# A change to a kernel

A Trainium2 kernel in Tile. Each change is traced through the code before it is run; then its result is given, and at the end why.

## The inputs

From the reference program:

~~~python
kernel_name = 'mk_macaron_d1_jaxref_r2_6da5e8'
~~~

The reference program's inputs, by name, type and shape:

~~~text
L0_attn_x: float32 [8, 1024, 512]
L0_attn_Wq: float32 [512, 512]
L0_attn_bq: float32 [512]
L0_attn_Wk: float32 [512, 512]
L0_attn_bk: float32 [512]
L0_attn_Wv: float32 [512, 512]
L0_attn_bv: float32 [512]
L0_attn_Wo: float32 [512, 512]
L0_attn_bo: float32 [512]
L0_ffn_w_router: float32 [512, 32]
L0_ffn_w_gate: float32 [32, 512, 512]
L0_ffn_w_up: float32 [32, 512, 512]
L0_ffn_w_down: float32 [32, 512, 512]
~~~

## The kernel

This version passes the check below.

~~~python
import math
from contextlib import ExitStack
import numpy as np
import concourse.bass as bass
import concourse.tile as tile
from concourse import mybir
from concourse._compat import with_exitstack
from concourse.bass_types import dram_disjoint_views
from concourse.masks import make_identity, make_upper_triangular
F32 = mybir.dt.float32
I32 = mybir.dt.int32
BF16 = mybir.dt.bfloat16
AF = mybir.ActivationFunctionType
ALU = mybir.AluOpType
AX = mybir.AxisListType
PSUM = bass.MemoryType.PSUM
DRAM = bass.MemoryType.DRAM
P = 128
NHEAD = 16
HD = 32
EPS = 1e-5
CAPACITY_FACTOR = 1.25
G = 8
WAIT, PE, DVE = "wait", "pe", "dve"
def at_once(steps):
    while True:
        try:
            next(steps)
        except StopIteration as end:
            return end.value
class Block:
    def __init__(self, nc, tc, T, D, E, F):
        self.nc, self.tc = nc, tc
        self.T, self.D, self.E, self.F = T, D, E, F
        self.NT, self.KD, self.KF = T // P, D // P, F // P
        self.C = int(math.ceil(CAPACITY_FACTOR * T / E))
        self.NB = -(-self.C // P)
        self.last = self.C - (self.NB - 1) * P
        assert E * self.NB <= P and self.last * 2 == P and D % 2 == 0
        self.NS = self.NB * E * P
    def constants(self, pool, w_router):
        nc = self.nc
        self.ident = pool.tile([P, P], F32, name="ident")
        make_identity(nc, self.ident)
        self.before = pool.tile([P, P], F32, name="before")
        make_upper_triangular(nc, self.before, val=1.0, diag=False)
        self.ones = pool.tile([P, P], F32, name="ones")
        nc.vector.memset(self.ones, 1.0)
        self.rev = pool.tile([P, G, self.E], F32, name="rev")
        nc.gpsimd.iota(
            self.rev, pattern=[[0, G], [-1, self.E]], base=self.E, channel_multiplier=0,
            allow_small_or_imprecise_dtypes=True,
        )
        self.token = pool.tile([P, self.NT], F32, name="token")
        nc.gpsimd.iota(
            self.token, pattern=[[P, self.NT]], base=0, channel_multiplier=1,
            allow_small_or_imprecise_dtypes=True,
        )
        self.w_router = pool.tile([P, self.KD, self.E], F32, name="w_router")
        nc.sync.dma_start(self.w_router, w_router.rearrange("(k p) e -> p k e", p=P))
        self.fold = pool.tile([P, self.E], F32, name="fold")
        nc.vector.tensor_copy(self.fold, self.ident[:, 0 : self.E])
        for k in range(1, P // self.E):
            nc.vector.tensor_tensor(
                self.fold, self.fold, self.ident[:, k * self.E : (k + 1) * self.E], ALU.add
            )
        self.power = pool.tile([P, G], F32, name="power")
        nc.vector.memset(self.power, -0.5)
    def stats(self, pool, mv, x):
        st = pool.tile([P, 6], F32, tag="bnst", bufs=4, name="st")
        self.nc.vector.bn_stats(st, x)
        self.nc.vector.bn_aggr(mv, st)
    def normalizing(self, pool, mv):
        nc, G = self.nc, mv.shape[1]
        r, n, r2, n2 = (
            pool.tile([P, G], F32, tag=name, name=name) for name in ("rstd", "nmr", "r2", "n2")
        )
        nc.vector.tensor_scalar(r, mv[:, :, 1], EPS, None, ALU.add)
        nc.gpsimd.tensor_tensor(r, r, self.power[:, 0:G], ALU.pow)
        nc.vector.scalar_tensor_tensor(n, mv[:, :, 0], -1.0, r, ALU.mult, ALU.mult)
        nc.vector.tensor_scalar(r2, r, 0.5, 1.0, ALU.mult, ALU.add)
        nc.vector.tensor_scalar(n2, n, 0.5, None, ALU.mult)
        return r, n, r2, n2
    def normalize(self, h, x, by, j):
        r, n, _, _ = by
        self.nc.scalar.activation(
            h, x, AF.Identity, bias=n[:, j : j + 1], scale=r[:, j : j + 1]
        )
    def rest(self, out, x, by, j, at=slice(0, P)):
        _, _, r2, n2 = by
        self.nc.vector.tensor_scalar(
            out, x, r2[at, j : j + 1], n2[at, j : j + 1], ALU.mult, ALU.add
        )
    def transposed(self, psum, tag, out, x):
        tp = psum.tile([P, self.KD, P], F32, tag=tag, name="tp")
        for k in range(self.KD):
            self.nc.tensor.transpose(tp[:, k, :], x[:, k * P : (k + 1) * P], self.ident)
        self.nc.scalar.copy(out, tp)
    def logits(self, hs, lg, pool, psum, tag, bufs=2):
        nc, E, KD = self.nc, self.E, self.KD
        xT = pool.tile([P, KD, 4 * P], F32, tag="xT", bufs=bufs, name="xT")
        for j, h in enumerate(hs):
            yield PE, 0.6
            self.transposed(psum, tag, xT[:, :, j * P : (j + 1) * P], h)
        yield WAIT, 1
        yield PE, 1.1
        pl = psum.tile([P, 4 * P], F32, tag=tag, name="pl")
        for k in range(KD):
            nc.tensor.matmul(
                pl[k * E : (k + 1) * E, :], self.w_router[:, k, :], xT[:, k, :],
                start=True, stop=True,
            )
        parts = pool.tile([P, 4 * P], F32, tag="parts", bufs=1, name="parts")
        nc.scalar.copy(parts, pl)
        yield WAIT, 1
        yield PE, 1.8
        lp = psum.tile([P, 4, E], F32, tag=tag, name="lp")
        for j in range(4):
            nc.tensor.matmul(
                lp[:, j, :], parts[:, j * P : (j + 1) * P], self.fold, start=True, stop=True
            )
        nc.vector.tensor_copy(lg, lp)
    def route(self, t0, lg, pool, psum, tag, carry, table):
        nc, E, C, G = self.nc, self.E, self.C, lg.shape[1]
        rev = self.rev[:, 0:G, :]
        def wide(name):
            return pool.tile([P, G, E], F32, tag=name, bufs=1, name=name)
        def narrow(name, dtype=F32):
            return pool.tile([P, G], dtype, tag=name, bufs=2, name=name)
        def over_e(x):
            return x.unsqueeze(2).to_broadcast([P, G, E])
        token = self.token[:, t0 : t0 + G]
        ex, oh = wide("ex"), wide("oh")
        mx, se, m = narrow("mx"), narrow("se"), narrow("m")
        row = pool.tile([P, G, 2], F32, tag="row", name="row")
        yield DVE, 1.5
        nc.vector.tensor_reduce(mx, lg, AX.X, ALU.max)
        nc.vector.tensor_tensor(ex, lg, over_e(mx), ALU.subtract)
        nc.scalar.activation(ex, ex, AF.Exp)
        nc.vector.tensor_tensor(lg, lg, over_e(mx), ALU.is_equal)
        nc.vector.tensor_tensor(lg, lg, rev, ALU.mult)
        yield DVE, 1.6
        nc.vector.tensor_reduce(m, lg, AX.X, ALU.max)
        nc.vector.tensor_tensor(oh, rev, over_e(m), ALU.is_equal)
        run = pool.tile([P, G + 1, E], F32, tag="run", bufs=2, name="run")
        nc.vector.tensor_copy(run[:, 0, :], carry)
        for j in range(G):
            nc.vector.tensor_tensor(run[:, j + 1, :], run[:, j, :], oh[:, j, :], ALU.add)
        yield WAIT, 1
        yield PE, 1.2
        pp = psum.tile([P, G, E], F32, tag=tag, name="pp")
        nc.tensor.matmul(
            pp.rearrange("p g e -> p (g e)"), self.before,
            oh.rearrange("p g e -> p (g e)"), start=True, stop=False,
        )
        nc.tensor.matmul(
            pp.rearrange("p g e -> p (g e)"), self.ones,
            run[:, 0:G, :].rearrange("p g e -> p (g e)"), start=False, stop=True,
        )
        nc.vector.tensor_tensor(lg, pp, oh, ALU.mult)
        yield DVE, 1.2
        nc.vector.tensor_reduce(se, ex, AX.X, ALU.add)
        nc.vector.reciprocal(se, se)
        nc.vector.tensor_scalar(row[:, :, 1], se, 0.5, None, ALU.mult)
        nc.vector.tensor_copy(row[:, :, 0], token)
        pos, ok, s, u = narrow("pos"), narrow("ok"), narrow("s"), narrow("u")
        slot = narrow("slot", I32)
        nc.vector.tensor_reduce(pos, lg, AX.X, ALU.add)
        yield DVE, 2.0
        nc.vector.scalar_tensor_tensor(s, m, float(-P), pos, ALU.mult, ALU.add)
        for i in range(1, self.NB):
            nc.vector.tensor_scalar(
                u, pos, float(i * P), float((E - 1) * P), ALU.is_ge, ALU.mult
            )
            nc.vector.tensor_tensor(s, s, u, ALU.add)
        nc.vector.tensor_scalar(ok, pos, float(C), None, ALU.is_lt)
        nc.vector.tensor_scalar(s, s, float(E * P - self.NS), None, ALU.add)
        nc.vector.tensor_tensor(s, s, token, ALU.subtract)
        nc.vector.tensor_tensor(s, s, ok, ALU.mult)
        nc.vector.tensor_tensor(s, s, token, ALU.add)
        nc.vector.tensor_scalar(slot, s, float(self.NS), None, ALU.add)
        for j in range(G):
            nc.gpsimd.indirect_dma_start(
                out=table[t0 + j],
                out_offset=bass.IndirectOffsetOnAxis(ap=slot[:, j : j + 1], axis=0),
                in_=row[:, j, :],
                in_offset=None,
            )
        return run[:, G, :]
    def experts(self, table, src, dst, w_gate, w_up, w_down):
        nc, tc, C, KD, KF, D, E, T = self.nc, self.tc, self.C, self.KD, self.KF, self.D, self.E, self.T
        NB, n, half = self.NB, self.last, self.D // 2
        parts = [(i, min(P, C - i)) for i in range(0, C, P)]
        wide = dram_disjoint_views(dst, E * NB)
        with (
            tc.tile_pool(name="et", bufs=1) as tp,
            tc.tile_pool(name="ew", bufs=2) as wp,
            tc.tile_pool(name="ea", bufs=2) as ap,
            tc.tile_pool(name="eps", bufs=2, space=PSUM) as ps,
        ):
            R = NB * E
            rows = tp.tile([R, P, 2], F32, name="slots")
            nc.sync.dma_start(rows, table[0 : self.NS, :].rearrange("(r s) c -> r s c", s=P))
            nc.vector.tensor_copy(rows[R - E : R, n:P, :], rows[R - E : R, 0:n, :])
            at = [tp.tile([P, R], F32, name=f"at{i}") for i in range(2)]
            for i in range(2):
                pt = ps.tile([P, R], F32, tag="tp", name="pt")
                nc.tensor.transpose(pt, rows[:, :, i], self.ident[:R, :R])
                nc.vector.tensor_copy(at[i], pt)
            ids, gates = at
            come, go = tp.tile([P, R], I32, name="come"), tp.tile([P, R], I32, name="go")
            nc.vector.tensor_scalar(come, ids, float(T - 1), None, ALU.min)
            nc.vector.tensor_copy(go[:, 0 : R - E], ids[:, 0 : R - E])
            for i in range(2):
                nc.vector.tensor_scalar(
                    go[i * n : (i + 1) * n, R - E : R], ids[i * n : (i + 1) * n, R - E : R],
                    2.0, float(i), ALU.mult, ALU.add,
                )
            for e in range(E):
                wg = wp.tile([P, KD, self.F], F32, tag="wg", name="wg")
                wu = wp.tile([P, KD, self.F], F32, tag="wu", name="wu")
                wd = wp.tile([P, KF, D], F32, tag="wd", name="wd")
                for t, w in ((wg, w_gate), (wu, w_up), (wd, w_down)):
                    nc.sync.dma_start(t, w[e].rearrange("(k p) f -> p k f", p=P))
                x = ap.tile([P, NB, D], F32, tag="x", name="x")
                mv = ap.tile([P, NB, 2], F32, tag="mv", name="mv")
                for i in range(NB):
                    nc.gpsimd.indirect_dma_start(
                        out=x[:, i, :], out_offset=None, in_=src,
                        in_offset=bass.IndirectOffsetOnAxis(
                            ap=come[:, i * E + e : i * E + e + 1], axis=0
                        ),
                    )
                    self.stats(ap, mv[:, i, :], x[:, i, :])
                by = self.normalizing(ap, mv)
                b = ap.tile([P, NB, D], F32, tag="b", name="b")
                for i in range(NB):
                    self.normalize(b[:, i, :], x[:, i, :], by, i)
                    if i < NB - 1:
                        self.rest(x[:, i, :], x[:, i, :], by, i)
                rest = ap.tile([P, half], F32, tag="rest", name="rest")
                for i in range(2):
                    p = slice(i * n, (i + 1) * n)
                    self.rest(
                        rest[p, :], x[p, NB - 1, i * half : (i + 1) * half], by, NB - 1, p
                    )
                bT = ap.tile([P, KD, C], F32, tag="bT", name="bT")
                for k in range(KD):
                    tp_ = ps.tile([P, C], F32, tag="tp", name="tp")
                    for i, (a, m) in enumerate(parts):
                        nc.tensor.transpose(
                            tp_[:, a : a + m], b[:m, i, k * P : (k + 1) * P],
                            self.ident[:m, :m],
                        )
                    nc.vector.tensor_copy(bT[:, k, :], tp_)
                a = ap.tile([P, KF, C], F32, tag="a", name="a")
                for f in range(KF):
                    gp = ps.tile([P, C], F32, tag="gp", name="gp")
                    up = ps.tile([P, C], F32, tag="up", name="up")
                    for acc, w in ((gp, wg), (up, wu)):
                        for k in range(KD):
                            nc.tensor.matmul(
                                acc, w[:, k, f * P : (f + 1) * P], bT[:, k, :],
                                start=(k == 0), stop=(k == KD - 1),
                            )
                    sg = ap.tile([P, C], F32, tag="sg", name="sg")
                    nc.scalar.activation(sg, gp, AF.Silu)
                    nc.vector.tensor_tensor(a[:, f, :], sg, up, ALU.mult)
                for i in range(NB):
                    yp = ps.tile([P, D], F32, tag="yp", name="yp")
                    ys = ap.tile([P, D], F32, tag="ys", bufs=3, name="ys")
                    gate = gates[:, i * E + e : i * E + e + 1]
                    index = go[:, i * E + e : i * E + e + 1]
                    to = wide[e * NB + i]
                    if i < NB - 1:
                        for f in range(KF):
                            nc.tensor.matmul(
                                yp, a[:, f, i * P : (i + 1) * P], wd[:, f, :],
                                start=(f == 0), stop=(f == KF - 1),
                            )
                        nc.vector.scalar_tensor_tensor(
                            ys, yp, gate, x[:, i, :], ALU.mult, ALU.add
                        )
                    else:
                        for f in range(KF):
                            for c in range(2):
                                nc.tensor.matmul(
                                    yp[c * n : (c + 1) * n, 0:half], a[:, f, i * P : C],
                                    wd[:, f, c * half : (c + 1) * half],
                                    start=(f == 0), stop=(f == KF - 1),
                                )
                        ys = ys[:, 0:half]
                        nc.vector.scalar_tensor_tensor(
                            ys, yp[:, 0:half], gate, rest, ALU.mult, ALU.add
                        )
                        to = to.rearrange("t (c d) -> (t c) d", c=2)
                    nc.gpsimd.indirect_dma_start(
                        out=to, out_offset=bass.IndirectOffsetOnAxis(ap=index, axis=0),
                        in_=ys, in_offset=None, bounds_check=to.shape[0] - 1, oob_is_err=False,
                    )
class Attention:
    SLOTS = 16
    def __init__(self, s, L, B, x1, x2, out, table, inverse, zero, weights, biases, cos, sin):
        self.s, self.nc, self.tc = s, s.nc, s.tc
        self.L, self.B, self.LT, self.KD = L, B, L // P, s.KD
        self.x1, self.x2, self.out, self.table, self.carry = x1, x2, out, table, zero
        self.inverse = inverse
        self.done = set()
        self.there = set()
        self.using = False
        self.weights, self.biases, self.cos, self.sin = weights, biases, cos, sin
        self.tasks, self.behind, self.half, self.now = [], [], None, 0
        self.hT, self.w_qk, self.qk, self.v, self.oT = ({} for _ in range(5))
        self.mrow, self.xs, self.mv = ({} for _ in range(3))
    def start(self, task, rank=2):
        entry = [task, None, 0, rank]
        self.tasks.insert(sum(other[3] <= rank for other in self.tasks), entry)
        self.advance(entry)
    def advance(self, entry):
        try:
            kind, n = next(entry[0])
        except StopIteration:
            self.tasks.remove(entry)
            return
        entry[1:3] = (kind, self.now + n) if kind == WAIT else (kind, n)
    def ready(self, kind):
        for entry in self.tasks:
            if entry[1] == kind and (kind != WAIT or entry[2] <= self.now):
                return entry
        return None
    def step(self, budget):
        for entry in list(self.tasks):
            while entry in self.tasks:
                if entry[1] == WAIT and entry[2] <= self.now:
                    self.advance(entry)
                elif entry[1] == DVE and budget > 0:
                    budget -= entry[2]
                    self.advance(entry)
                else:
                    break
    def finish(self):
        while self.tasks:
            self.now += 1
            self.step(100)
            while entry := self.ready(PE):
                self.advance(entry)
    def group(self):
        try:
            next(self.half)
        except StopIteration:
            self.half = None
    def stage(self, tops, sums, fill, begin):
        for i in range(self.SLOTS):
            self.now += 1
            if tops:
                tops[i]()
            for rank, task in begin.get(i, ()):
                self.start(task, rank)
            self.step(2.0)
            if self.half:
                assert i not in fill
                self.group()
            elif i in fill:
                group, whole = fill[i]
                self.half = group()
                self.group()
                if whole:
                    self.group()
            elif entry := self.ready(PE):
                self.advance(entry)
            behind, self.behind = self.behind, []
            if sums:
                sums[i]()
            self.divides = False
            for f in behind:
                f()
            if not self.half and not self.divides and (entry := self.ready(PE)):
                self.advance(entry)
    def run(self):
        nc, tc = self.nc, self.tc
        F, KD = mybir.EngineType, self.KD
        with (
            tc.tile_pool(name="bw", bufs=1) as wp,
            tc.tile_pool(name="b", bufs=2) as pool,
            tc.tile_pool(name="bps", bufs=1, space=PSUM) as psum,
        ):
            self.pool, self.psum = pool, psum
            self.constants(wp)
            with tc.manual_schedule(engines={F.PE, F.Activation, F.DVE, F.Pool}):
                for half in range(2):
                    self.start(self.prepare(0, half, 0))
                    self.finish()
                self.load_qk(0, 0)
                for f in self.project(0, 0):
                    at_once(f())
                    self.now += 1
                    self.step(100)
                self.finish()
                units = [(b, c) for b in range(self.B) for c in range(KD)]
                for i, (b, c) in enumerate(units):
                    self.stage(
                        self.tops(b, c), self.sums(*units[i - 1]) if i else None,
                        self.fill(b, c), self.begin(b, c),
                    )
                self.stage(None, self.sums(*units[-1]), {}, {})
                for f in self.behind:
                    f()
                self.finish()
                b = self.B - 1
                self.load_o()
                for half in range(2):
                    for f in self.output(b, half):
                        at_once(f())
                    self.start(self.finished(b, half))
                    self.finish()
    def begin(self, b, c):
        tasks = {}
        if c == 0:
            tasks[1] = [(0, self.loaded(2))]
        if c == 1:
            tasks[6] = [(0, self.loaded(3))]
            if b + 1 < self.B:
                tasks[8] = [(1, self.prepare(b + 1, 0, 3))]
        if c == 2:
            if b + 1 < self.B:
                tasks[8] = [(1, self.prepare(b + 1, 1, 5))]
            if b > 0:
                tasks[5] = [(2, self.finished(b - 1, 0))]
        if c == 3 and b > 0:
            tasks[15] = [(2, self.finished(b - 1, 1))]
        return tasks
    def fill(self, b, c):
        qk = self.project(*self.following(b, c))
        o = [self.output(b - 1, half) for half in range(2)] if b > 0 else [[], []]
        if c == 0:
            self.v_groups = self.values(b)
        v = self.v_groups
        groups, begins, whole = (
            (qk + v[:5], (0, 1, 3, 5, 7, 9, 11, 13, 15), (0,)),
            (v[5:] + qk + o[0][:2], (1, 2, 4, 6, 8, 9, 11, 13, 15), (1, 8)),
            (o[0][2:] + qk, (1, 3, 5, 7, 9, 11) if o[0] else (5, 7, 9, 11), ()),
            (o[1][:3] + qk + o[1][3:], None, (0,)),
        )[c]
        if c == 3:
            begins = ((0, 1, 3) if o[1] else ()) + ((5, 7, 9, 11) if qk else ()) + (13,)
        return {i: (group, i in whole) for i, group in zip(begins, groups)}
    def following(self, b, c):
        return (b, c + 1) if c + 1 < self.KD else (b + 1, 0)
    def constants(self, wp):
        nc, s, KD, L = self.nc, self.s, self.KD, self.L
        D = s.D
        bq, bk, bv, bo = self.biases
        self.cs = wp.tile([P, L], F32, name="cs")
        self.sn = wp.tile([P, L], F32, name="sn")
        nc.sync.dma_start(self.cs, self.cos)
        nc.sync.dma_start(self.sn, self.sin)
        self.bias = wp.tile([P, 3, KD], F32, name="bias")
        for i, a in enumerate((bq, bk, bv)):
            nc.sync.dma_start(self.bias[:, i, :], a)
        self.scale = 1.0 / math.sqrt(HD)
        nc.vector.tensor_scalar(
            self.bias[:, 0, :], self.bias[:, 0, :], self.scale, None, ALU.mult
        )
        self.ident16 = wp.tile([P, P], BF16, name="ident16")
        nc.vector.tensor_copy(self.ident16, s.ident)
        self.ones16 = wp.tile([P, P], BF16, name="ones16")
        nc.vector.memset(self.ones16, 1.0)
        self.pieces = [wp.tile([P, 4, 4, HD], BF16, name=f"pieces{i}") for i in range(2)]
        for t in self.pieces:
            nc.vector.memset(t, 0.0)
        bo_ = self.pool.tile([P, D], F32, tag="o", bufs=1, name="bo")
        nc.sync.dma_start(bo_, bo.partition_broadcast(P))
        self.load_o()
        pb = self.psum.tile([P, D], F32, tag="m", name="pb")
        for k in range(KD):
            wide = self.pool.tile([P, P], F32, tag="wide", name="wide")
            nc.vector.tensor_copy(wide, self.bias[:, 2, k : k + 1].to_broadcast([P, P]))
            nc.tensor.matmul(
                pb, wide, self.w_vo[:, k, :], start=(k == 0), stop=(k == KD - 1)
            )
        nc.vector.tensor_tensor(bo_, bo_, pb, ALU.add)
        self.bo16 = wp.tile([P, D], BF16, name="bo16")
        nc.vector.memset(self.bo16, 0.0)
        piece = self.pool.tile([P, D], BF16, tag="piece", bufs=1, name="piece")
        for i in range(3):
            nc.vector.tensor_copy(piece, bo_)
            p = slice(i * 32, i * 32 + 1)
            nc.vector.tensor_copy(self.bo16[p, :], piece[p, :])
            nc.vector.tensor_tensor(bo_, bo_, piece, ALU.subtract)
    def load(self, a):
        self.w_vo = self.pool.tile([P, self.KD, self.s.D], F32, tag="wvo", bufs=1, name="wvo")
        self.nc.sync.dma_start(self.w_vo, a.rearrange("(k p) e -> p k e", p=P))
    def load_o(self):
        self.load(self.weights[3])
    def loaded(self, which):
        self.load(self.weights[which])
        yield from ()
    def prepare(self, b, half, later):
        nc, s, pool, D = self.nc, self.s, self.pool, self.s.D
        xs = []
        for j in range(4):
            t = b * self.LT + half * 4 + j
            x = pool.tile([P, D], F32, tag="xt", bufs=4, name="xt")
            nc.sync.dma_start(x, self.x1[t * P : (t + 1) * P, :])
            xs.append(x)
        yield WAIT, 1
        since = self.now
        mv = pool.tile([P, 4, 2], F32, tag="mv", name="mv")
        for j, x in enumerate(xs):
            yield DVE, 0.9
            s.stats(pool, mv[:, j, :], x)
        yield DVE, 0.9
        by = s.normalizing(pool, mv)
        def row(j):
            h = pool.tile([P, D], F32, tag="h", name="h")
            s.normalize(h, xs[j], by, j)
            return h
        yield WAIT, 1
        h = row(0)
        yield WAIT, max(1, later + since - self.now)
        self.hT[b, half] = hT = pool.tile([P, self.KD, 4 * P], F32, tag="hT", bufs=3, name="hT")
        for j in range(4):
            ahead = row(j + 1) if j < 3 else None
            yield PE, 0.6
            s.transposed(self.psum, "m", hT[:, :, j * P : (j + 1) * P], h)
            h = ahead
        self.there.add((b, half))
    def load_qk(self, b, c):
        w = self.pool.tile([P, 2, self.KD, P], F32, tag="wqk", name="wqk")
        for which in range(2):
            self.nc.sync.dma_start(
                w[:, which, :, :],
                self.weights[which][:, c * P : (c + 1) * P].rearrange("(k p) e -> p k e", p=P),
            )
        self.w_qk[b, c] = w
    def project(self, b, c):
        nc, pool, KD = self.nc, self.pool, self.KD
        if b == self.B:
            return []
        self.load_qk(*self.following(b, c))
        w = self.w_qk[b, c]
        self.qk[b, c] = dst = []
        work = []
        for n in range(2):
            for which in range(2):
                def group(n=n, which=which):
                    assert (b, n) in self.there
                    if n == 0:
                        name = "qk"[which]
                        dst.append(pool.tile([P, self.L], F32, tag=name, bufs=3, name=name))
                    acc = self.psum.tile([P, 512], F32, tag="m", name="pq")
                    for k in range(KD):
                        if k == KD // 2:
                            yield
                        nc.tensor.matmul(
                            acc, w[:, which, k, :], self.hT[b, n][:, k, :],
                            start=(k == 0), stop=(k == KD - 1),
                        )
                    self.start(self.rotated(dst[which], which, c, n, acc))
                work.append(group)
        return work
    def rotated(self, dst, which, c, n, acc):
        nc, pool = self.nc, self.pool
        cols = slice(n * 512, (n + 1) * 512)
        raw = pool.tile([P, 512], F32, tag="raw", name="raw")
        rot = pool.tile([P, 512], F32, tag="rot", name="rot")
        nc.scalar.activation(
            raw, acc, AF.Identity, bias=self.bias[:, which, c : c + 1],
            scale=self.scale if which == 0 else 1.0,
        )
        half = HD // 2
        for h in range(P // HD):
            a, m, z = h * HD, h * HD + half, (h + 1) * HD
            nc.sync.dma_start(rot[a:m, :], raw[m:z, :])
            nc.sync.dma_start(rot[m:z, :], raw[a:m, :])
        yield WAIT, 1
        nc.gpsimd.tensor_tensor(raw, raw, self.cs[:, cols], ALU.mult)
        yield WAIT, 1
        yield DVE, 1.4
        nc.vector.tensor_tensor(rot, rot, self.sn[:, cols], ALU.mult)
        nc.vector.tensor_tensor(dst[:, cols], raw, rot, ALU.add)
        self.done.add((c, which, n))
    def values(self, b):
        nc, KD, D, LT = self.nc, self.KD, self.s.D, self.LT
        self.v[b] = {}
        work = []
        for t in range(LT):
            def group(t=t):
                self.v[b][t] = v = self.pool.tile([P, D], F32, tag="v", bufs=12, name="v")
                acc = self.psum.tile([P, D], F32, tag="m", name="pv")
                hT, at = self.hT[b, t // 4], t % 4 * P
                for k in range(KD):
                    if k == KD // 2:
                        yield
                    nc.tensor.matmul(
                        acc, hT[:, k, at : at + P], self.w_vo[:, k, :],
                        start=(k == 0), stop=(k == KD - 1),
                    )
                nc.scalar.copy(v, acc)
            work.append(group)
        return work
    def scores(self, left, right, before=None):
        nc = self.nc
        scs = []
        for pair in (0, 2):
            sc = self.psum.tile([P, 2, 512], F32, tag="s", bufs=3, name="sc")
            if before:
                for i in range(2):
                    before(sc[:, i, :], pair + i)
            for i in range(2):
                at = slice((pair + i) * HD, (pair + i + 1) * HD)
                nc.tensor.matmul(
                    sc[:, i, :], left[at, :], right[at, :], start=not before, stop=True
                )
            scs.append((pair, sc))
        return scs
    def tops(self, b, c):
        nc = self.nc
        q, k = self.qk[b, c]
        assert self.done == {(c, i, n) for i in range(2) for n in range(2)}, (b, c, self.done, self.tasks)
        self.done.clear()
        self.mrow[b, c] = {}
        bursts = []
        for g in range(2):
            held = {}
            for j in range(4):
                for n in range(2):
                    def burst(g=g, j=j, n=n, held=held):
                        if j == n == 0:
                            held["nm"] = self.pool.tile([P, 2, 4, 4], F32, tag="nm", name="nm")
                        t = g * 4 + j
                        scs = self.scores(
                            q[:, t * P : (t + 1) * P], k[:, n * 512 : (n + 1) * 512]
                        )
                        for pair, sc in scs:
                            nc.vector.tensor_reduce(
                                held["nm"][:, n, j, pair : pair + 2], sc, AX.X, ALU.max,
                                negate=True,
                            )
                        if j == 3 and n == 1:
                            self.start(self.rows_of(b, c, g, held["nm"]), rank=0)
                    bursts.append(burst)
        return bursts
    def rows_of(self, b, c, g, nm):
        nc, pool = self.nc, self.pool
        yield DVE, 1.2
        m = pool.tile([P, 4, 4], F32, tag="top", name="top")
        p = self.pieces[g]
        nc.vector.tensor_tensor(m, nm[:, 0, :, :], nm[:, 1, :, :], ALU.min)
        for i in range(3):
            nc.vector.tensor_copy(p[:, :, :, i], m)
            if i < 2:
                nc.vector.tensor_tensor(m, m, p[:, :, :, i], ALU.subtract)
        yield WAIT, 1
        yield PE, 0.6
        tp = self.psum.tile([P, 4, P], BF16, tag="m", name="tp16")
        for t in range(4):
            nc.tensor.transpose(
                tp[:, t, :], p[:, t, :, :].rearrange("p h d -> p (h d)"), self.ident16
            )
        self.mrow[b, c][g] = row = pool.tile([P, 512], BF16, tag="mrow", bufs=4, name="mrow")
        nc.scalar.copy(row, tp.rearrange("p t q -> p (t q)"))
    def sums(self, b, c):
        nc, pool, LT = self.nc, self.pool, self.LT
        q, k = self.qk[b, c]
        bursts = []
        self.oT[b, c] = {}
        for n in range(2):
            held = {}
            for t in range(LT):
                def burst(t=t, n=n, held=held):
                    row = self.mrow[b, c][n]
                    def shift(sc, h):
                        at = h * HD
                        nc.tensor.matmul(
                            sc, self.ones16[at : at + 3, :], row[at : at + 3, :],
                            start=True, stop=False,
                        )
                    scs = self.scores(
                        k[:, t * P : (t + 1) * P], q[:, n * 512 : (n + 1) * 512], shift
                    )
                    prs = []
                    for pair, sc in scs:
                        pr = pool.tile([P, 2, 512], F32, tag="pr", bufs=6, name="pr")
                        nc.scalar.activation(pr, sc, AF.Exp)
                        prs.append(pr)
                    self.behind.append(lambda: self.weighed(b, c, n, t, prs, held))
                bursts.append(burst)
        return bursts
    def weighed(self, b, c, n, t, prs, held):
        nc, LT = self.nc, self.LT
        if t == 0:
            held["po"] = self.psum.tile([P, 512], F32, tag="po", name="po")
        for h in range(4):
            at = h * HD
            nc.tensor.matmul(
                held["po"][at : at + HD, :], self.v[b][t][:, c * P + at : c * P + at + HD],
                prs[h // 2][:, h % 2, :], start=(t == 0), stop=(t == LT - 1),
            )
        if t == 0:
            held["acc"] = prs
        elif t < LT - 1:
            (a, b_), (p, q) = held["acc"], prs
            nc.vector.tensor_tensor(a, a, p, ALU.add)
            nc.vector.tensor_tensor(b_[:, 0, :], b_[:, 0, :], q[:, 0, :], ALU.add)
            nc.gpsimd.tensor_tensor(b_[:, 1, :], b_[:, 1, :], q[:, 1, :], ALU.add)
        else:
            self.divides = True
            self.start(self.divided(b, c, n, [held["acc"], prs], held["po"]))
    def divided(self, b, c, n, parts, po):
        nc, pool = self.nc, self.pool
        den = self.psum.tile([P, 512], F32, tag="m", name="pd")
        for i, prs in enumerate(parts):
            for h in range(4):
                at = h * HD
                nc.tensor.matmul(
                    den[at : at + HD, :], self.s.ones[:, 0:HD], prs[h // 2][:, h % 2, :],
                    start=(i == 0), stop=(i == len(parts) - 1),
                )
        o = pool.tile([P, 512], F32, tag="o", bufs=1, name="o")
        nc.scalar.copy(o, po)
        d = pool.tile([P, 512], F32, tag="d", bufs=1, name="d")
        nc.scalar.copy(d, den)
        few = pool.tile([P, 16], F32, tag="few", bufs=1, name="few")
        for h in range(4):
            at = h * HD
            nc.sync.dma_start(few[at : at + HD, :], d[at : at + 1, :])
        yield WAIT, 1
        yield DVE, 0.3
        nc.vector.reciprocal(few, few)
        nc.sync.dma_start(self.inverse[n].rearrange("h (p f) -> (h p) f", f=16), few)
        for h in range(4):
            at = h * HD
            nc.sync.dma_start(
                d[at : at + HD, :], self.inverse[n][h : h + 1, :].partition_broadcast(HD)
            )
        yield WAIT, 2
        self.oT[b, c][n] = oT = pool.tile([P, 512], F32, tag="oT", bufs=9, name="oT")
        nc.gpsimd.tensor_tensor(oT, o, d, ALU.mult)
    def output(self, b, half):
        nc, pool, KD, D = self.nc, self.pool, self.KD, self.s.D
        work = []
        for j in range(4):
            def group(j=j):
                if j == 0:
                    assert not self.using
                    self.using = True
                    self.mv[b, half] = pool.tile([P, 4, 2], F32, tag="mv3", name="mv3")
                    self.xs[b, half] = []
                t = b * self.LT + half * 4 + j
                x = pool.tile([P, D], F32, tag="xr", bufs=4, name="xr")
                nc.sync.dma_start(x, self.x1[t * P : (t + 1) * P, :])
                acc = self.psum.tile([P, D], F32, tag="m", name="px")
                nc.tensor.matmul(acc, self.ones16, self.bo16, start=True, stop=False)
                for c in range(KD):
                    if c == KD // 2:
                        yield
                    nc.tensor.matmul(
                        acc, self.oT[b, c][half][:, j * P : (j + 1) * P], self.w_vo[:, c, :],
                        start=False, stop=(c == KD - 1),
                    )
                nc.vector.tensor_tensor(x, x, acc, ALU.add)
                nc.sync.dma_start(self.x2[t * P : (t + 1) * P, :], x)
                self.start(self.measured(self.mv[b, half][:, j, :], x))
                self.xs[b, half].append(x)
            work.append(group)
        return work
    def measured(self, mv, x):
        yield DVE, 0.9
        self.s.stats(self.pool, mv, x)
    def finished(self, b, half):
        nc, s, pool, D = self.nc, self.s, self.pool, self.s.D
        xs = self.xs[b, half]
        yield DVE, 0.9
        by = s.normalizing(pool, self.mv[b, half])
        t0 = b * self.LT + half * 4
        def row(j):
            h = pool.tile([P, D], F32, tag="h3", name="h3")
            s.normalize(h, xs[j], by, j)
            s.rest(xs[j], xs[j], by, j)
            t = t0 + j
            nc.sync.dma_start(self.out[t * P : (t + 1) * P, :], xs[j])
            self.using = j < 3
            return h
        def rows():
            h = row(0)
            for j in range(4):
                ahead = row(j + 1) if j < 3 else None
                yield h
                h = ahead
        yield WAIT, 1
        lg = pool.tile([P, 4, s.E], F32, tag="lg", bufs=1, name="lg")
        yield from s.logits(rows(), lg, pool, self.psum, "m", bufs=1)
        self.carry = yield from s.route(
            t0, lg, pool, self.psum, "m", self.carry, self.table
        )
@with_exitstack
def tile_macaron(
    ctx: ExitStack, tc: tile.TileContext, x, wqT, wkT, wvT, woT, bq, bk, bv, bo,
    w_router, w_gate, w_up, w_down, cos, sin, out,
):
    nc = tc.nc
    B, L, D = x.shape
    E, _, F = w_gate.shape
    T = B * L
    s = Block(nc, tc, T, D, E, F)
    NT, NG = s.NT, s.NT // G
    dram = ctx.enter_context(tc.tile_pool(name="dram", bufs=1, space=DRAM))
    x1 = dram.tile([T, D], F32, name="x1")
    x2 = dram.tile([T, D], F32, name="x2")
    tables = [dram.tile([s.NS + T, 2], F32, name=f"table{i}") for i in range(2)]
    inverse = [dram.tile([P // HD, 512], F32, name=f"inverse{i}") for i in range(2)]
    const = ctx.enter_context(tc.tile_pool(name="const", bufs=1))
    s.constants(const, w_router)
    zero = const.tile([P, E], F32, name="zero")
    nc.vector.memset(zero, 0.0)
    xf = x.rearrange("b l d -> (b l) d")
    of = out.rearrange("b l d -> (b l) d")
    with (
        tc.tile_pool(name="a", bufs=3) as pool,
        tc.tile_pool(name="aps", bufs=6, space=PSUM) as psum,
    ):
        none = pool.tile([P, s.NS // P, 2], F32, tag="none", bufs=1, name="none")
        nc.vector.memset(none[:, :, 0], float(T))
        nc.vector.memset(none[:, :, 1], 0.0)
        for table in tables:
            nc.scalar.dma_start(
                table[0 : s.NS, :].rearrange("(p r) c -> p r c", p=P), none
            )
        views = dram_disjoint_views(tables[0], NT)
        carry = zero
        for g in range(NG):
            rows = slice(g * G * P, (g + 1) * G * P)
            xg = pool.tile([P, G, D], F32, tag="xg", name="xg")
            hg = pool.tile([P, G, D], F32, tag="hg", name="hg")
            mv = pool.tile([P, G, 2], F32, tag="mv", name="mv")
            nc.sync.dma_start(xg, xf[rows, :].rearrange("(j p) d -> p j d", p=P))
            for j in range(G):
                s.stats(pool, mv[:, j, :], xg[:, j, :])
            by = s.normalizing(pool, mv)
            for j in range(G):
                s.normalize(hg[:, j, :], xg[:, j, :], by, j)
                s.rest(xg[:, j, :], xg[:, j, :], by, j)
            nc.sync.dma_start(x1[rows, :].rearrange("(j p) d -> p j d", p=P), xg)
            lg = pool.tile([P, G, E], F32, tag="lg", name="lg")
            for j in range(0, G, 4):
                at_once(s.logits(
                    [hg[:, j + i, :] for i in range(4)], lg[:, j : j + 4, :], pool, psum, "ps"
                ))
            carry = at_once(s.route(g * G, lg, pool, psum, "ps", carry, views))
    s.experts(tables[0], xf, x1, w_gate, w_up, w_down)
    Attention(
        s, L, B, x1, x2, of, dram_disjoint_views(tables[1], NT), inverse, zero,
        (wqT, wkT, wvT, woT), (bq, bk, bv, bo), cos, sin,
    ).run()
    s.experts(tables[1], x2, of, w_gate, w_up, w_down)
def rope(L):
    f = np.float32
    inv = f(1.0) / np.power(f(10000.0), np.arange(0, HD, 2, dtype=f) / f(HD))
    freqs = inv[:, None] * np.arange(L, dtype=f)[None, :]
    c, s = np.cos(freqs).astype(f), np.sin(freqs).astype(f)
    return np.tile(np.concatenate([c, c]), (P // HD, 1)), np.tile(
        np.concatenate([-s, s]), (P // HD, 1)
    )
def kernel(**inputs):
    import concourse.bacc as bacc
    from concourse.bass_utils import run_bass_kernel_spmd
    i = {k: np.asarray(v) for k, v in inputs.items()}
    x = i["L0_attn_x"]
    cos, sin = rope(x.shape[1])
    given = {"x": x}
    given |= {f"w{n}T": i[f"L0_attn_W{n}"].T for n in "qkvo"}
    given |= {f"b{n}": i[f"L0_attn_b{n}"].reshape(-1, P).T for n in "qkv"}
    given |= {"bo": i["L0_attn_bo"]}
    given |= {n: i[f"L0_ffn_{n}"] for n in ("w_router", "w_gate", "w_up", "w_down")}
    given |= {"cos": cos, "sin": sin}
    nc = bacc.Bacc("TRN2", target_bir_lowering=False, num_devices=1)
    arrays, args = {}, {}
    for name, a in given.items():
        a = np.ascontiguousarray(a)
        arrays[f"in_{name}"] = a
        args[name] = nc.dram_tensor(
            f"in_{name}", a.shape, mybir.dt.from_np(a.dtype), kind="ExternalInput"
        ).ap()
    out = nc.dram_tensor("out", x.shape, F32, kind="ExternalOutput").ap()
    with tile.TileContext(nc) as tc:
        tile_macaron(tc, **args, out=out)
    r = run_bass_kernel_spmd(nc, [arrays], core_ids=[0])
    return r.results[0]["out"]
~~~

## The check

Each version is built for the chip and then run in the instruction-level simulator with its race detector on. The run must end, and the outputs must be finite and agree with the reference within bounds. A version can fail by a data race, a semaphore race, a deadlock, NaN or inf, wrong values, a read of memory that it has not written, or a refusal by the build. The simulator fills memory that was never written with NaN and refuses most reads of bytes that still belong to an earlier tile. Tile gives a tile its slot at its first write; tiles of one tag take their slots in the order in which the code first writes them, while other ready work may be reordered; a deadlock over slots is found when the kernel is built. The race detector takes semaphore waits and drains, with what follows from them, as order. Queue order serves between TensorE's matmuls and transposes, except in the row-tile case below; on another engine it does not order a compute instruction's write after an earlier compute instruction's read, whatever the distance. It also counts as data races, when nothing orders them, two engines on one PSUM bank and 32-partition quadrant, reads included; two matmuls from different row tiles of one tiling mode into one bank and quadrant; and two Pool instructions in which different Q7 cores both read or both write the same 16 partitions, the cores being counted from each operand's start partition. A wait on an engine's compute instruction covers its earlier compute instructions. Most reads of SBUF or PSUM bytes last written under another tensor's name are refused, padding included.

## Change 1, to the kernel above

~~~diff
--- before.py
+++ after.py
@@ -310,6 +310,7 @@
         self.using = False
         self.weights, self.biases, self.cos, self.sin = weights, biases, cos, sin
         self.tasks, self.behind, self.half, self.now = [], [], None, 0
+        self.credit = 0.0
         self.hT, self.w_qk, self.qk, self.v, self.oT = ({} for _ in range(5))
         self.mrow, self.xs, self.mv = ({} for _ in range(3))
     def start(self, task, rank=2):
@@ -328,13 +329,14 @@
             if entry[1] == kind and (kind != WAIT or entry[2] <= self.now):
                 return entry
         return None
-    def step(self, budget):
+    def step(self, share=1.8):
+        self.credit = min(self.credit + share, max(share, 2.7))
         for entry in list(self.tasks):
             while entry in self.tasks:
                 if entry[1] == WAIT and entry[2] <= self.now:
                     self.advance(entry)
-                elif entry[1] == DVE and budget > 0:
-                    budget -= entry[2]
+                elif entry[1] == DVE and self.credit >= entry[2]:
+                    self.credit -= entry[2]
                     self.advance(entry)
                 else:
                     break
@@ -356,7 +358,7 @@
                 tops[i]()
             for rank, task in begin.get(i, ()):
                 self.start(task, rank)
-            self.step(2.0)
+            self.step()
             if self.half:
                 assert i not in fill
                 self.group()
@@ -402,11 +404,13 @@
                         self.tops(b, c), self.sums(*units[i - 1]) if i else None,
                         self.fill(b, c), self.begin(b, c),
                     )
-                self.stage(None, self.sums(*units[-1]), {}, {})
+                b = self.B - 1
+                self.stage(
+                    None, self.sums(*units[-1]), {}, {1: [(2, self.finished(b - 1, 1))]}
+                )
                 for f in self.behind:
                     f()
                 self.finish()
-                b = self.B - 1
                 self.load_o()
                 for half in range(2):
                     for f in self.output(b, half):
@@ -416,18 +420,18 @@
     def begin(self, b, c):
         tasks = {}
         if c == 0:
-            tasks[1] = [(0, self.loaded(2))]
+            tasks[2] = [(0, self.loaded(2))]
+            if b > 1:
+                tasks[1] = [(2, self.finished(b - 2, 1))]
         if c == 1:
             tasks[6] = [(0, self.loaded(3))]
             if b + 1 < self.B:
-                tasks[8] = [(1, self.prepare(b + 1, 0, 3))]
+                tasks[0] = [(1, self.prepare(b + 1, 0, 3))]
         if c == 2:
             if b + 1 < self.B:
-                tasks[8] = [(1, self.prepare(b + 1, 1, 5))]
+                tasks[8] = [(2, self.prepare(b + 1, 1, 4))]
             if b > 0:
-                tasks[5] = [(2, self.finished(b - 1, 0))]
-        if c == 3 and b > 0:
-            tasks[15] = [(2, self.finished(b - 1, 1))]
+                tasks[5] = [(1, self.finished(b - 1, 0))]
         return tasks
     def fill(self, b, c):
         qk = self.project(*self.following(b, c))
@@ -436,13 +440,13 @@
             self.v_groups = self.values(b)
         v = self.v_groups
         groups, begins, whole = (
-            (qk + v[:5], (0, 1, 3, 5, 7, 9, 11, 13, 15), (0,)),
+            (qk + v[:5], (1, 2, 4, 6, 8, 9, 11, 13, 15), (1, 8)),
             (v[5:] + qk + o[0][:2], (1, 2, 4, 6, 8, 9, 11, 13, 15), (1, 8)),
             (o[0][2:] + qk, (1, 3, 5, 7, 9, 11) if o[0] else (5, 7, 9, 11), ()),
-            (o[1][:3] + qk + o[1][3:], None, (0,)),
+            (o[1][:2] + qk + o[1][2:], None, ()),
         )[c]
         if c == 3:
-            begins = ((0, 1, 3) if o[1] else ()) + ((5, 7, 9, 11) if qk else ()) + (13,)
+            begins = ((1, 3) if o[1] else ()) + ((5, 7, 9, 11) if qk else ()) + (13, 15)
         return {i: (group, i in whole) for i, group in zip(begins, groups)}
     def following(self, b, c):
         return (b, c + 1) if c + 1 < self.KD else (b + 1, 0)
@@ -556,7 +560,7 @@
                             acc, w[:, which, k, :], self.hT[b, n][:, k, :],
                             start=(k == 0), stop=(k == KD - 1),
                         )
-                    self.start(self.rotated(dst[which], which, c, n, acc))
+                    self.start(self.rotated(dst[which], which, c, n, acc), rank=0)
                 work.append(group)
         return work
     def rotated(self, dst, which, c, n, acc):
~~~

### Trace

1. The diff, hunk by hunk.
   - `__init__`: adds `self.credit`.
   - `step`: the per-slot budget becomes a carried credit, capped at `max(share, 2.7)`. A DVE step now needs `self.credit >= entry[2]`.
   - `stage`: calls `self.step()` with share 1.8.
   - `run`: the last stage starts `finished(b - 1, 1)` at slot 1.
   - `begin`: `loaded(2)` goes to slot 2 (tag `wvo`). `finished(b - 2, 1)` goes to (b,0) slot 1. `prepare(b+1,0)` goes to (b,1) slot 0. `prepare(b+1,1)` gets rank 2 and later 4. `finished(b-1,0)` goes from rank 2 to rank 1.
   - `fill`: new begins for c=0 and c=3 (tags `m`, `v`, `xr`, `oT`).
   - `project`: `rotated` gets rank 0.

2. Credit. Can any DVE step never be afforded? The largest yield is 2.0 and the cap is 2.7. In `finish`, `self.step(100)` gives a cap of 100, and the next `step()` trims it to 2.7. No step is unaffordable.

3. Fill slots, c=0: `qk + v[:5]` is nine groups at 1 (whole), 2-3, 4-5, 6-7, 8 (whole), 9-10, 11-12, 13-14, 15 and slot 0 of c=1. c=1 begins at 1, so `assert i not in fill` holds at its slot 0. For c=3 with b>0 the groups sit at 1, 3, 5, 7, 9, 11, 13, 15, and the last spills into slot 0 of the next stage, whose fill begins at 1 (or is `{}` at the end). For b=0 only the four qk groups exist and `zip` stops. For the last b, qk is empty and o[1] lands at 1, 3, 13, 15. No collision.

4. `wvo`, one buffer. The spilled half of `output(b-1,1)` reads `self.w_vo` at slot 0 of (b+1,0). `tasks[2] = [(0, self.loaded(2))]` replaces it only at slot 2, and the first v group is at slot 8. The last v group ends at slot 5 of c=1, before `loaded(3)` at slot 6. Each group sees its own weight.

5. `oT`, nine buffers. The tile (b,2,1) is the first that needs a slot freed by `output(b-1,1)`. Its `divided` starts at slot 0 of (b+1,0) and reaches the multiply at slot 3 at the earliest (WAIT 1, DVE, WAIT 2). The last reading matmuls are issued at slot 0. The slot is free in code order.

6. `v`, twelve buffers. `v[b+1][4]` needs the slot of `v[b][0]`, whose last reader is `weighed(b,3,1,0)`, issued at slot 9 of (b+1,0). The new copy comes at slot 0 of (b+1,1). This follows the read.

7. `hT`, three buffers. `hT[b+1,1]` reuses the slot of `hT[b,0]`, whose last matmuls are the n=0 groups of (b,2), slots 5 to 8. `prepare(b+1,1)` starts at slot 8 and still has waits and five DVE steps before its transposes. No early write.

8. Build-time asserts. Could `self.done` be incomplete? The last rotated task starts at slot 12, waits twice, and is due for its 1.4 at slot 14. It is rank 0, and a slot's credit is at least 1.8, so the fourth entry is in by slot 15. Could `(b, n) in self.there` fail? `prepare(b+1,0)` has more than 30 slots. `prepare(b+1,1)` needs 4.5 of credit from slot 9 of c=2; roughly 12.6 arrives by slot 15, against about 5.4 for rank 0. That leaves its four PE steps for slot 15 and for c=3 slots 0 to 8. A hand count leaves room, without proving every slot.

9. The rank of `finished(b-1,0)`. Who writes the four columns of its `mv3` tile, and are they all written before it reads them? The writer is `self.start(self.measured(self.mv[b, half][:, j, :], x))`, one task per row at the default rank 2. Each first yields `DVE, 0.9` and only then calls `s.stats`, so `bn_aggr(mv, st)` is emitted later, by a `step`.

10. Stage (1,2) by hand. `o[0][2:]` holds rows 2 and 3 at begins 1 and 3.
    - Slot 3: `self.step()` runs, then row 3's group issues its first half.
    - Slot 4: `self.step()` runs first; then `self.group()` finishes row 3 and starts `measured` for `mv[:, 3, :]`. It stops at its DVE yield. The rest of slot 4 calls only `ready(PE)`.
    - Slot 5: before `step`, `tasks[5] = [(1, self.finished(b - 1, 0))]` is started. The insertion index is `sum(other[3] <= rank ...)` with rank 1, so it lands before every rank-2 entry, row 3's `measured` included. It too yields `DVE, 0.9`.

11. Can credit reverse the two? `step` walks the list in order. `finished` is met first, with the same cost of 0.9, and credit only falls during the walk. If 0.9 is not available for `finished`, it is not available for `measured` either, and the order recurs in the next slot. So on every credit value `finished` advances first and runs `by = s.normalizing(pool, self.mv[b, half])`.

12. What that issues: `nc.vector.tensor_scalar(r, mv[:, :, 1], EPS, None, ALU.add)` over all four rows, then `scalar_tensor_tensor` over `mv[:, :, 0]`. Row 3 of the tile has no writer yet in the traced code. Could Tile repair the order? Its dependencies come from accesses as traced; the later `bn_aggr` becomes a write after a read. The DVE is also inside `manual_schedule`. Nothing makes the read wait for a write that follows it.

13. What lies there: this is the first `mv3` tile, `mv[0, 0]`, slotted by its row 0 write. The bytes of row 3 are either never written (NaN) or last written under a tensor of an earlier pool. Both are an invalid read. In the passing version the same task had rank 2 and was inserted behind `measured`, which protected it.

14. The moved `finished(b-2,1)` and the last stage's `finished(b-1,1)` keep rank 2. They start at slot 1, after row 3's `measured` was queued at slot 0, so equal rank puts them behind it. Those two are sound.

15. Weighing. The slot, buffer and weight moves close, and the asserts appear to hold. The rank-1 `finished(b-1,0)` normalizes with row 3's mean and variance unwritten, on every schedule, first at stage (1,2). NaN further on would be only a consequence. The forecast is a refused read of unwritten or foreign bytes in the `mv3` tile.

Verdict before the run: it reads memory that it has not written, or goes out of bounds (chance of passing: 4 in 100).

### Result

The version read memory that it had not written, or went out of bounds.

~~~text
RuntimeError: Attempt to read data for sbuf tensor mv3_10397 (id: 1440) accessed memory that's partially uninitialized
~~~

## Trying a fix

Steps 9 to 13 already found this: `mv3_10397` is the `mv3` tile of `finished(b - 1, 0)`, partially uninitialized in its fourth row. The repair needs rank 2 there, behind `measured`. Rank 2 on `prepare(b + 1, 1)` completes the same swap and would leave it behind that task's PE steps.

~~~diff
--- before.py
+++ after.py
@@ -430,7 +430,7 @@
         if c == 2:
             if b + 1 < self.B:
-                tasks[8] = [(2, self.prepare(b + 1, 1, 4))]
+                tasks[8] = [(1, self.prepare(b + 1, 1, 4))]
             if b > 0:
-                tasks[5] = [(1, self.finished(b - 1, 0))]
+                tasks[5] = [(2, self.finished(b - 1, 0))]
         return tasks
     def fill(self, b, c):
~~~

Equal rank inserts `finished` after row 3's `measured`, so all four `mv3` rows are written first. The hidden risk is `assert (b, n) in self.there` at slot 9 of c=3: slot 8 offers no PE turn, and with both tasks at rank 2 a hand count leaves one transpose undone from b=2 on. With `prepare` at rank 1 its four transposes end before that slot 9, and the route still closes around slot 0 of the next stage. The count is tight but favourable. Chance of passing: 77 in 100.

The patched version passed the check.

The run confirms that the read of unwritten `mv3` bytes is gone. The patch cures the fault: equal rank puts `measured` first again. It gives up both rank changes in `begin` for c=2, but keeps the new wait of `prepare(b + 1, 1)`, the carried credit, rank 0 for `rotated` and the slot moves. No run tested the rank of `prepare` alone, so the hand count of one missing transpose, and the slots named for the PE steps, stay unproven. The patched version was not run on a chip.

## Why change 1 failed

The deciding rule is that Tile takes dependencies from accesses as traced, so nothing makes a read wait for a write issued after it. Before the change, `finished` and `measured` both had rank 2, and `other[3] <= rank` kept the earlier-queued `measured` ahead. The patched version restores that. A chip (not run) would normalize row 3 with whatever bytes lay there, so its results would be harmed.

The trace in hindsight. The forecast was right. Steps 9 to 12 decided it, and they hold.

Step 8 is incomplete. Its "about 5.4 for rank 0" leaves out the rank-1 `finished(b-1,0)`, whose DVE and PE steps also precede the rank-2 `prepare(b+1,1)`, and it admits that it proves no margin. It also counts c=3 up to slot 8 as room for the PE steps. Slot 8 gives them no turn: the group begun at slot 7 takes the first, and `self.divides`, set by the last `weighed` of n=0, bars the second. Its conclusion still held, since the asserts run while the kernel is traced, and the failing version got past them to the simulator.

The message is about reading data, not a failed assert or a slot deadlock; the doubts of steps 5 to 8 did not stop the build. Step 13's alternative, never written or foreign bytes, is settled by the message's "partially uninitialized": never written.

To carry over. When a generator task's rank is raised in a hand-ordered scheduler, check the rank of each task that writes what it reads: equal rank may have been the only thing keeping the writer first.
